# Ordering the reuse of the double-buffered gate/up product in the FFN stage of a hand-synchronised AdaLN transformer block

A Trainium2 kernel in raw Bass, reviewed for correctness before it was run.

## The reference

~~~python
import numpy as np
import jax
import jax.numpy as jnp
def _softmax(x, axis=-1):
    return jax.nn.softmax(x, axis=axis)
def _gelu(x):
    return jax.nn.gelu(x, approximate=True)
def _silu(x):
    return jax.nn.silu(x)
def _sigmoid(x):
    return jax.nn.sigmoid(x)
def _layernorm(x, axis=-1, eps=1e-05):
    m = jnp.mean(x, axis=axis, keepdims=True)
    v = jnp.var(x, axis=axis, keepdims=True)
    return (x - m) / jnp.sqrt(v + eps)
def _scatter_add(tgt, idx, src, axis=0):
    return tgt.at[idx].add(src)
def _segment_sum(src, seg, n):
    return jax.ops.segment_sum(src, seg, n)
kernel_name = 'mk_adaln_d1_jaxref_r8_479349'
def setup_inputs(seed: int=0):
    np.random.seed(seed)
    _w = jnp.asarray
    def _L0_attn_setup():
        import jax, jax.numpy as jnp
        import numpy as np
        B, S, H = (4, 256, 256)
        key = jax.random.key(seed)
        k1, k2, k3 = jax.random.split(key, 3)
        xav_qkv = float(np.sqrt(6.0 / (H + 3 * H)))
        xav_out = float(np.sqrt(6.0 / (H + H)))
        return {'hidden_states': jax.random.normal(k1, (B, S, H), dtype=jnp.float32), 'w_qkv': jax.random.uniform(k2, (3 * H, H), minval=-xav_qkv, maxval=xav_qkv, dtype=jnp.float32), 'b_qkv': jnp.zeros((3 * H,), dtype=jnp.float32), 'w_out': jax.random.uniform(k3, (H, H), minval=-xav_out, maxval=xav_out, dtype=jnp.float32), 'b_out': jnp.zeros((H,), dtype=jnp.float32)}
    _L0_attn_in = _L0_attn_setup()
    def _L0_ffn_setup():
        import jax, jax.numpy as jnp
        import numpy as np
        GROUP_SIZE = 64
        def ternary_quant(w_fp32, g=GROUP_SIZE):
            w = w_fp32.astype(jnp.bfloat16)
            w_g = w.reshape(-1, g)
            scale = jnp.clip(jnp.mean(jnp.abs(w_g), axis=-1, keepdims=True), 1e-08, None)
            q = jnp.clip(jnp.round(w_g / scale), -1, 1)
            w_hat = (q * scale).reshape(w.shape)
            return w + jax.lax.stop_gradient(w_hat - w)
        def rms_norm(x):
            eps = jnp.finfo(x.dtype).eps.astype(jnp.float32)
            xf = x.astype(jnp.float32)
            inv = jax.lax.rsqrt(jnp.mean(xf * xf, axis=-1, keepdims=True) + eps)
            return (xf * inv).astype(x.dtype)
        key = jax.random.key(seed)
        k1, k2, k3 = jax.random.split(key, 3)
        B, S, D = (2, 256, 256)
        H = 4 * D
        x = jax.random.normal(k1, (B, S, D), dtype=jnp.float32).astype(jnp.bfloat16)
        w_gate_up = jax.random.normal(k2, (2 * H, D), dtype=jnp.float32) * 0.02
        w_proj = jax.random.normal(k3, (D, H), dtype=jnp.float32) * 0.02
        return {'x': x, 'w_gate_up': w_gate_up, 'w_proj': w_proj}
    _L0_ffn_in = _L0_ffn_setup()
    _L0_c = _w((lambda *s: np.random.randn(*s).astype(np.float32) * 0.05)(2, 256))
    _L0_wmod = _w((lambda *s: np.random.randn(*s).astype(np.float32) * 0.05)(256, 6 * 256) * 256 ** (-0.5))
    _d = {'L0_attn_hidden_states': _L0_attn_in['hidden_states'], 'L0_attn_w_qkv': _L0_attn_in['w_qkv'], 'L0_attn_b_qkv': _L0_attn_in['b_qkv'], 'L0_attn_w_out': _L0_attn_in['w_out'], 'L0_attn_b_out': _L0_attn_in['b_out'], 'L0_ffn_w_gate_up': _L0_ffn_in['w_gate_up'], 'L0_ffn_w_proj': _L0_ffn_in['w_proj'], 'L0_c': _L0_c, 'L0_wmod': _L0_wmod}
    _x0 = _d['L0_attn_hidden_states']
    _d['L0_attn_hidden_states'] = jax.random.normal(jax.random.fold_in(jax.random.key(seed), 1), (2, 512, 256), dtype=_x0.dtype)
    del _x0
    return _d
def reference(L0_attn_hidden_states, L0_attn_w_qkv, L0_attn_b_qkv, L0_attn_w_out, L0_attn_b_out, L0_ffn_w_gate_up, L0_ffn_w_proj, L0_c, L0_wmod):
    def _L0_attn_ref(hidden_states, w_qkv, b_qkv, w_out, b_out):
        import jax, jax.numpy as jnp
        import numpy as np
        B, S, H = (4, 256, 256)
        Bc, Sc, Hc = hidden_states.shape
        scaling = jnp.sqrt(jnp.asarray(Hc, hidden_states.dtype))
        qkv = jnp.einsum('bsh,oh->bso', hidden_states, w_qkv) + b_qkv
        q, k, v = jnp.split(qkv, 3, axis=-1)
        scores = jnp.einsum('bqh,bkh->bqk', q, k) / scaling
        probs = jax.nn.softmax(scores, axis=-1)
        context = jnp.einsum('bqk,bkh->bqh', probs, v)
        out = jnp.einsum('bsh,oh->bso', context, w_out) + b_out
        return out
    def _L0_ffn_ref(x, w_gate_up, w_proj):
        import jax, jax.numpy as jnp
        import numpy as np
        GROUP_SIZE = 64
        def ternary_quant(w_fp32, g=GROUP_SIZE):
            w = w_fp32.astype(jnp.bfloat16)
            w_g = w.reshape(-1, g)
            scale = jnp.clip(jnp.mean(jnp.abs(w_g), axis=-1, keepdims=True), 1e-08, None)
            q = jnp.clip(jnp.round(w_g / scale), -1, 1)
            w_hat = (q * scale).reshape(w.shape)
            return w + jax.lax.stop_gradient(w_hat - w)
        def rms_norm(x):
            eps = jnp.finfo(x.dtype).eps.astype(jnp.float32)
            xf = x.astype(jnp.float32)
            inv = jax.lax.rsqrt(jnp.mean(xf * xf, axis=-1, keepdims=True) + eps)
            return (xf * inv).astype(x.dtype)
        wq_gu = ternary_quant(w_gate_up)
        gu = jnp.einsum('bsd,hd->bsh', x, wq_gu)
        gate, up = jnp.split(gu, 2, axis=-1)
        h = jax.nn.silu(gate) * up
        hn = rms_norm(h)
        wq_p = ternary_quant(w_proj)
        return jnp.einsum('bsh,dh->bsd', hn, wq_p)
    x = L0_attn_hidden_states
    mod = (_silu(L0_c) @ L0_wmod).reshape(L0_c.shape[0], 6, 1, -1)
    sa, ca, ga, sb, cb, gb = (mod[:, 0], mod[:, 1], mod[:, 2], mod[:, 3], mod[:, 4], mod[:, 5])
    ga = (2 * (ga >= 0) - 1) * jnp.maximum(jnp.abs(ga), 0.25)
    gb = (2 * (gb >= 0) - 1) * jnp.maximum(jnp.abs(gb), 0.25)
    h = _layernorm(x, axis=-1) * (1 + ca) + sa
    x = x + ga * _L0_attn_ref(h, L0_attn_w_qkv, L0_attn_b_qkv, L0_attn_w_out, L0_attn_b_out)
    h = _layernorm(x, axis=-1) * (1 + cb) + sb
    x = x + gb * _L0_ffn_ref(h, L0_ffn_w_gate_up, L0_ffn_w_proj)
    return x
_drawn_inputs = setup_inputs
def setup_inputs(seed=0):
    import zlib
    import numpy as np
    out = dict(_drawn_inputs(seed))
    spreads = {'L0_attn_b_qkv': (0.0, 0.333), 'L0_attn_b_out': (0.0, 0.338)}
    factors = {}
    for name, (base, spread) in spreads.items():
        noise = np.random.default_rng([zlib.crc32(name.encode()), seed]).standard_normal(out[name].shape)
        drawn = base * np.exp(spread * noise) if base else spread * noise
        out[name] = jnp.asarray(drawn.astype(out[name].dtype))
    for name, factor in factors.items():
        out[name] = (out[name] * factor).astype(out[name].dtype)
    return out
~~~

## The kernel before

This version failed with a data race:

~~~text
RaceCondition: Single-core race (core 0)
WRITE(g32) without proper synchronization with prior op READ(g32) which is DVE instruction #185, but this WRITE is only synchronized with DVE instructions through #183.
Prior Instruction I-787 : DVE TensorTensor wait:S[s_ghi]>=1 out=[dt.float32r@glo_set:[[8192, 128], [1, 512]]] in=[dt.float32@g32_set:[[1024, 128], [1, 512]], dt.float32@ghi_set:[[8192, 128], [1, 512]]] op=AluOpType.subtract  update:S[s_glo]++1
Current Instruction I-792 : DVE TensorTensor wait:S[s_sq]>=1 out=[dt.float32@g32_set:[[1024, 128], [1, 512]]] in=[dt.float32@bank2_set:[[512, 128], [1, 512]], dt.float32@sg_set:[[1024, 128], [1, 512]]] op=AluOpType.mult  update:S[s_g]++1
~~~

~~~python
import concourse.bass as bass
from concourse import mybir
from contextlib import ExitStack
F32 = mybir.dt.float32
F32R = mybir.dt.float32r
BF16 = mybir.dt.bfloat16
FP16 = mybir.dt.float16
ALU = mybir.AluOpType
ACT = mybir.ActivationFunctionType
AX = mybir.AxisListType
P = 128
B, S, D = 2, 512, 256
HID = 4 * D
TB = S // P
NT = B * TB
DC = D // P
HT = HID // P
GROUP = 64
CH = 1024
NG = CH // GROUP
GU_CHUNKS = 2 * HID * D // (P * CH)
PR_CHUNKS = D * HID // (P * CH)
NCH = GU_CHUNKS + PR_CHUNKS
CT = HT // PR_CHUNKS
STAGE = 4
SCALE = 1.0 / 16.0
LN_EPS = 1e-5
RMS_EPS = 2.0 ** -23
MIN_SCALE = 1.0011717677116394e-08
MAGIC = 1.5 * 2.0 ** 23
SPLIT = 1.0 + 2.0 ** -9
SA, CA, GA, SB, CB, GB = range(6)
QORDER = [0, 2, 1, 3, 4, 5]
BLOCKS = [(0, 0), (0, 1), (1, 0), (1, 1)]
HIDDEN = [(c, b, t) for c, b in BLOCKS for t in range(CT)]
_ORDER = [
    ("cols", 6), ("zT", 0, 0, 4), ("zT", 0, 1, 5), ("modA", 6), ("A", 0), ("woT", 7), ("vecs", 1),
    ("T", 0, 0, 2), ("T", 0, 1, 3), ("M", 0), ("small", 6), ("V", 0, 6), ("V", 1, 7), ("V", 2, 6),
    ("V", 3, 7), ("gaB", 4), ("gcbB", 5), ("S", 0, 0), ("S", 1, 1), ("zT", 1, 0, 4), ("zT", 1, 1, 5),
    ("T", 1, 0, 2), ("T", 1, 1, 3), ("V", 4, 6), ("V", 5, 7), ("V", 6, 6), ("V", 7, 7),
]
def _attention_order():
    out = []
    for n in range(NT):
        out.append(("PT", n, 2 + n % 2))
        if n + 2 < NT:
            out.append(("S", n + 2, n % 2))
        out.append(("PV", n, 6 + n % 2))
        if n == 1:
            out += [("modB", 4), ("gbB", 5)]
        if n in (4, 6):
            out.append(("wT", QORDER[(n - 4) // 2], 5))
        if n == 5:
            out += [("z2T", 0, 0, 4)]
            out += [("z2T", 0, 1, 5)]
    return out
_ORDER += _attention_order()
def _ffn_order():
    out, u = [], 0
    for k, (c, b) in enumerate(BLOCKS):
        for t in range(CT):
            out += [("gate", u, u % 2), ("up", u, 2 + u % 2)]
            if k == 0 and t == 1:
                out += [("z2T", 1, 0, 4), ("z2T", 1, 1, 5)]
            if k == 1 and t in (1, 3):
                out.append(("wT", QORDER[2 + t // 2], 5 - t // 2))
            if k == 2 and t in (1, 3):
                out.append(("wT", QORDER[4 + t // 2], 5 - t // 2))
            u += 1
    out.append(("ms", 0, 4))
    out += [("Y", i, 6 + i % 2) for i in range(TB)]
    out.append(("ms", 1, 5))
    out += [("Y", i, 6 + i % 2) for i in range(TB, NT)]
    return out
_ORDER += _ffn_order()
USES, BEFORE, _last = {}, {}, {}
for _u in _ORDER:
    _bank, _use = _u[-1], _u[:-1]
    USES[_use] = (_bank, sum(1 for _b, _ in USES.values() if _b == _bank))
    if _bank in _last:
        BEFORE[_use] = _last[_bank]
    _last[_bank] = _use
def build(nc, x_d, wqkv_d, bqkv_d, wout_d, bout_d, wgu_d, wpr_d, c_d, wmod_d, out_d):
    ctx = ExitStack()
    with ctx:
        attention = ExitStack()
        def sb(name, shape, dt=F32, scope=ctx):
            return scope.enter_context(nc.sbuf_tensor(name, shape, dt))
        def sem(name):
            return ctx.enter_context(nc.semaphore(name))
        x = sb("x", [P, NT, D])
        z = sb("z", [P, NT, D])
        ident = sb("ident", [P, P])
        identb = sb("identb", [P, P], BF16)
        ones = sb("ones", [P, P])
        rows = sb("rows", [6, D])
        cols = sb("cols_sb", [P, 2, DC, 6])
        ec = sb("ec", [P, 2, B])
        e1 = sb("e1", [P, 2, B])
        rc = sb("rc", [P, 2, B])
        sc = sb("sc", [P, 2, B])
        modc = sb("modc", [P, 6, DC, B])
        gabs = sb("gabs", [P, DC, B])
        gsgn = sb("gsgn", [P, DC, B])
        cbo = sb("cbo", [P, DC])
        gcb = sb("gcb", [P, DC, B])
        diag = sb("diag", [P, 4, P])
        diag2 = sb("diag2", [P, 4, P])
        gaB = sb("gaB_sb", [P, B, D])
        gcbB = sb("gcbB_sb", [P, B, D])
        gbB = sb("gbB_sb", [P, B, D])
        uk = sb("uk", [P, DC])
        bqr = sb("bqr", [P, 2, P])
        bqbk = sb("bqbk", [P, 1])
        cqs = sb("cqs", [P, NT])
        stats = sb("stats", [P, NT, 6])
        mv = sb("mv", [P, NT, 2])
        stats2 = sb("stats2", [P, NT, 6])
        mv2 = sb("mv2", [P, NT, 2])
        ve = sb("ve", [P, NT])
        ve2 = sb("ve2", [P, NT])
        rstd = sb("rstd", [P, NT])
        rstd2 = sb("rstd2", [P, NT])
        nhalf = sb("nhalf", [P, NT])
        rowmax = sb("rowmax", [P, NT])
        smax = sb("smax", [P, NT])
        nbias = sb("nbias", [P, NT])
        rsum = sb("rsum", [P, NT])
        rinv = sb("rinv", [P, NT])
        msq = sb("msq", [P, NT])
        rms = sb("rms", [P, NT])
        raw = sb("raw", [P, STAGE, CH])
        wq = sb("wq", [P, NCH, CH], BF16)
        gsum = sb("gsum", [P, NCH, NG])
        gscale = sb("gscale", [P, NCH, NG], BF16)
        gsplit = sb("gsplit", [P, NCH, NG])
        ginv = sb("ginv", [P, NCH, NG])
        ratio = sb("ratio", [P, CH], FP16)
        tern = sb("tern", [P, CH], BF16)
        ternc = sb("ternc", [P, CH], BF16)
        what = sb("what", [P, CH], BF16)
        diff = sb("diff", [P, CH], BF16)
        wguT = sb("wguT", [P, GU_CHUNKS, DC, CT, P], F32R)
        wprT = sb("wprT", [P, HT, D], F32R)
        h2 = sb("h2", [P, DC, S])
        h2hi = sb("h2hi", [P, DC, B, S], F32R)
        h2lo = sb("h2lo", [P, DC, B, S], F32R)
        wqkv = sb("wqkv", [P, 3, 2, D], scope=attention)
        wout = sb("wout", [P, DC, D], scope=attention)
        wmod = sb("wmod", [P, 2, 6 * D], scope=attention)
        woT = sb("woT_sb", [P, 2, D], scope=attention)
        A = sb("A_sb", [P, DC, D], scope=attention)
        M = sb("M_sb", [P, DC, D + 2], scope=attention)
        hT = sb("hT", [P, DC, B, S], scope=attention)
        TT = sb("TT", [P, DC, B, S], scope=attention)
        V = sb("V_sb", [P, NT, D], scope=attention)
        prob = sb("prob", [P, 2, S], scope=attention)
        probT = sb("probT", [P, 2, TB, P], scope=attention)
        attention.close()
        ghi = sb("ghi", [P, B, HT, S], F32R)
        glo = sb("glo", [P, B, HT, S], F32R)
        sg = sb("sg", [P, 2, S])
        g32 = sb("g32", [P, 2, S])
        sq = sb("sq", [P, 2, S])
        acc = sb("acc", [P, B, S])
        y = sb("y", [P, 2, D])
        bank = [ctx.enter_context(nc.psum_tensor(f"bank{k}", [P, 512], F32)) for k in range(8)]
        bank_written = [sem(f"bank_written{k}") for k in range(8)]
        d_rows = sem("d_rows")
        d_x = [sem(f"d_x{k}") for k in range(2 * B)]
        d_wqk, d_wv, d_wout = sem("d_wqk"), sem("d_wv"), sem("d_wout")
        d_modA, d_modB = sem("d_modA"), sem("d_modB")
        d_w = [sem(f"d_w{k}") for k in range(NCH)]
        d_out = sem("d_out")
        s_const = sem("s_const")
        s_pool = sem("s_pool")
        s_dve = sem("s_dve")
        s_cols = sem("s_cols")
        s_ec = sem("s_ec")
        s_sc = sem("s_sc")
        s_bqr = sem("s_bqr")
        s_mv = sem("s_mv")
        s_rstd = sem("s_rstd")
        s_z = sem("s_z")
        s_mod = sem("s_mod")
        s_cbo = sem("s_cbo")
        s_res = sem("s_res")
        s_y = sem("s_y")
        s_modA = sem("s_modA")
        s_modB = sem("s_modB")
        s_A = sem("s_A")
        s_woT = sem("s_woT")
        s_M = sem("s_M")
        s_vecs = sem("s_vecs")
        s_diag = sem("s_diag")
        s_B = sem("s_B")
        s_hT = sem("s_hT")
        s_T = sem("s_T")
        s_V = sem("s_V")
        s_xb = sem("s_xb")
        s_nb = sem("s_nb")
        s_prob = sem("s_prob")
        s_probT = sem("s_probT")
        s_mv2 = sem("s_mv2")
        s_rstd2 = sem("s_rstd2")
        s_z2 = sem("s_z2")
        s_h2 = sem("s_h2")
        s_hi = sem("s_hi")
        s_lo = sem("s_lo")
        s_cast = sem("s_cast")
        s_wq = sem("s_wq")
        s_wT = sem("s_wT")
        s_sg = sem("s_sg")
        s_g = sem("s_g")
        s_ghi = sem("s_ghi")
        s_glo = sem("s_glo")
        s_sq = sem("s_sq")
        s_acc = sem("s_acc")
        s_msq = sem("s_msq")
        s_rms = sem("s_rms")
        s_out = sem("s_out")
        def written(eng, *use):
            k, n = USES[use]
            eng.wait_ge(bank_written[k], n + 1)
            return bank[k]
        def reader_done(name, *at):
            if name in ("S", "PT", "PV", "V", "gate", "up", "Y", "ms"):
                return {"S": s_prob, "PT": s_probT, "PV": s_res, "V": s_V, "gate": s_sg, "up": s_g,
                        "Y": s_y, "ms": s_msq}[name], at[0] + 1
            if name in ("zT", "T", "z2T"):
                return {"zT": s_hT, "T": s_T, "z2T": s_h2}[name], DC * at[0] + at[1] + 1
            if name == "wT":
                return s_wT, QORDER.index(at[0]) + 1
            return {"cols": (s_cols, 1), "modA": (s_mod, 1), "modB": (s_mod, 2), "A": (s_A, 1),
                    "woT": (s_woT, 1), "vecs": (s_vecs, 1), "M": (s_M, 1), "small": (s_cbo, 1),
                    "gaB": (s_B, 1), "gcbB": (s_B, 2), "gbB": (s_B, 3)}[name]
        def added(u):
            return sum(1 for c, b, t in HIDDEN[:u + 1] if c * CT + t)
        block = ctx.enter_context(nc.Block())
        @block.sync
        def _(sp):
            x_v = x_d.rearrange("b (p i) d -> b p (i d)", p=P)
            sp.dma_start(rows[0:2, :], c_d).then_inc(d_rows, 16)
            sp.dma_start(rows[2:5, :], bqkv_d.rearrange("(r d) -> r d", r=3)).then_inc(d_rows, 16)
            sp.dma_start(rows[5:6, :], bout_d.rearrange("(r d) -> r d", r=1)).then_inc(d_rows, 16)
            def load_x(b):
                for half in range(2):
                    i = TB // 2 * half
                    sp.dma_start(x[:, b * TB + i:b * TB + i + 2, :].rearrange("p i d -> p (i d)"),
                                 x_v[b, :, i * D:(i + 2) * D]).then_inc(d_x[2 * b + half], 16)
            load_x(0)
            wmod_v = wmod_d.rearrange("(p k) n -> p k n", p=P)
            wqkv_v = wqkv_d.rearrange("(m p j) d -> p m (j d)", m=3, p=P)
            wqkv_s = wqkv[:, :, :, :].rearrange("p m j d -> p m (j d)")
            sp.dma_start(wmod[:, :, 0:3 * D], wmod_v[:, :, 0:3 * D]).then_inc(d_modA, 16)
            sp.dma_start(wqkv_s[:, 0:2, :], wqkv_v[:, 0:2, :]).then_inc(d_wqk, 16)
            sp.dma_start(wqkv_s[:, 2, :], wqkv_v[:, 2, :]).then_inc(d_wv, 16)
            sp.dma_start(wout[:, :, :], wout_d.rearrange("(o p) d -> p o d", p=P)).then_inc(d_wout, 16)
            load_x(1)
            sp.dma_start(wmod[:, :, 3 * D:6 * D], wmod_v[:, :, 3 * D:6 * D]).then_inc(d_modB, 16)
            gu_v = wgu_d.rearrange("(c p t) d -> c p (t d)", p=P, t=CT)
            pr_v = wpr_d.rearrange("(o p) h -> o p h", p=P)
            for k, c in enumerate(QORDER):
                if k >= STAGE:
                    sp.wait_ge(s_cast, k - STAGE + 1)
                src = gu_v[c] if c < GU_CHUNKS else pr_v[c - GU_CHUNKS]
                sp.dma_start(raw[:, k % STAGE, :], src).then_inc(d_w[k], 16)
            out_v = out_d.rearrange("b (p i) d -> b p (i d)", p=P)
            for n in range(0, NT, 2):
                sp.wait_ge(s_out, n + 2)
                b, i = n // TB, n % TB
                sp.dma_start(out_v[b, :, i * D:(i + 2) * D],
                             x[:, n:n + 2, :].rearrange("p i d -> p (i d)")).then_inc(d_out, 16)
            sp.wait_ge(d_out, 16 * NT // 2)
        @block.gpsimd
        def _(pool):
            pool.memset(ident[:, :], 0.0).then_inc(s_pool, 1)
            pool.memset(ones[:, :], 1.0).then_inc(s_const, 1)
            pool.memset(nhalf[:, :], -0.5).then_inc(s_const, 1)
            pool.wait_ge(s_pool, 1)
            pool.affine_select(out=ident[:, :], in_=ident[:, :], compare_op=ALU.not_equal, fill=1.0,
                               base=0, pattern=[[-1, P]], channel_multiplier=1).then_inc(s_pool, 1)
            pool.wait_ge(s_pool, 2)
            pool.tensor_scalar(identb[:, :], ident[:, :], 1.0, None, ALU.mult).then_inc(s_const, 1)
            chain = [2]
            def link(ins):
                chain[0] += 1
                ins.then_inc(s_pool, 1)
                pool.wait_ge(s_pool, chain[0])
            pool.wait_ge(s_const, 3)
            def rstd_of(b):
                t = slice(b * TB, b * TB + TB)
                pool.wait_ge(s_mv, b + 1)
                link(pool.tensor_scalar(ve[:, t], mv[:, t, 1], LN_EPS, None, ALU.add))
                pool.tensor_tensor(rstd[:, t], ve[:, t], nhalf[:, t], ALU.pow).then_inc(s_rstd, 1)
            def add_bias(n):
                pool.wait_ge(s_B, 2)
                pool.wait_ge(s_z, n + 1)
                pool.tensor_tensor(x[:, n, :], x[:, n, :], gcbB[:, n // TB, :], ALU.add).then_inc(s_xb, 1)
            def cast(k):
                pool.wait_ge(d_w[k], 16)
                pool.tensor_scalar(wq[:, QORDER[k], :], raw[:, k % STAGE, :], 1.0, None,
                                   ALU.mult).then_inc(s_cast, 1)
            def rstd2_of(n):
                pool.wait_ge(s_mv2, n + 1)
                link(pool.tensor_scalar(ve2[:, n:n + 1], mv2[:, n, 1:2], LN_EPS, None, ALU.add))
                pool.tensor_tensor(rstd2[:, n:n + 1], ve2[:, n:n + 1], nhalf[:, n:n + 1],
                                   ALU.pow).then_inc(s_rstd2, 1)
            def upper(b):
                for dc in range(DC):
                    pool.wait_ge(s_h2, DC * b + dc + 1)
                    pool.tensor_scalar(h2hi[:, dc, b, :], h2[:, dc, :], 1.0, None, ALU.mult).then_inc(s_hi, 1)
            rstd_of(0)
            rstd_of(1)
            for n in range(TB):
                add_bias(n)
            cast(0)
            for n in range(TB, NT):
                add_bias(n)
            cast(1)
            for n in range(NT):
                rstd2_of(n)
                if n == 1:
                    cast(2)
                if n == 2:
                    cast(3)
                if n == TB:
                    upper(0)
                if n == TB + 1:
                    cast(4)
                if n == TB + 2:
                    cast(5)
            upper(1)
            for u, (c, b, t) in enumerate(HIDDEN):
                if c * CT + t == 0:
                    continue
                pool.wait_ge(s_sq, u + 1)
                ins = pool.tensor_tensor(acc[:, b, :], acc[:, b, :], sq[:, u % 2, :], ALU.add)
                ins.then_inc(s_acc, 1)
                pool.wait_ge(s_acc, added(u))
            for b in range(B):
                t = slice(b * TB, b * TB + TB)
                pool.wait_ge(s_msq, b + 1)
                pool.tensor_tensor(rms[:, t], msq[:, t], nhalf[:, t], ALU.pow).then_inc(s_rms, 1)
        @block.scalar
        def _(act):
            act.wait_ge(s_cols, 1)
            act.activation(ec[:, :, :], cols[:, 0, :, 0:2], ACT.Exp, scale=-1.0).then_inc(s_ec, 1)
            def h_chunk(b, dc):
                ps = written(act, "zT", b, dc)
                if b == 0 and dc == 0:
                    act.wait_ge(s_modA, 1)
                ins = act.activation(hT[:, dc, b, :], ps[:, :], ACT.Identity, bias=modc[:, SA, dc, b:b + 1],
                                     scale=modc[:, CA, dc, b:b + 1])
                ins.then_inc(s_hT, 1)
            def t_chunk(b, dc):
                ps = written(act, "T", b, dc)
                if b == 0 and dc == 0:
                    act.wait_ge(s_vecs, 1)
                ins = act.activation(TT[:, dc, b, :], ps[:, :], ACT.Identity, bias=uk[:, dc:dc + 1])
                ins.then_inc(s_T, 1)
            def spread(name, dst):
                ps = written(act, name)
                ins = act.activation(dst[:, :, :].rearrange("p b d -> p (b d)"), ps[:, :], ACT.Copy)
                ins.then_inc(s_B, 1)
            def exponentials(n):
                ps = written(act, "S", n)
                act.wait_ge(s_nb, n + 1)
                if n >= 2:
                    written(act, "PT", n - 2)
                ins = act.activation(prob[:, n % 2, :], ps[:, :], ACT.Exp, bias=nbias[:, n:n + 1],
                                     scale=SCALE, accum_out=rsum[:, n:n + 1])
                ins.then_inc(s_prob, 1)
            def prob_t(n):
                ps = written(act, "PT", n)
                if n >= 2:
                    written(act, "PV", n - 2)
                ins = act.activation(probT[:, n % 2, :, :].rearrange("p k q -> p (k q)"), ps[:, :], ACT.Copy)
                ins.then_inc(s_probT, 1)
            def h2_chunk(b, dc):
                ps = written(act, "z2T", b, dc)
                if b == 0 and dc == 0:
                    act.wait_ge(s_modB, 1)
                if b == 1:
                    act.wait_ge(s_lo, dc + 1)
                ins = act.activation(h2[:, dc, :], ps[:, :], ACT.Identity, bias=modc[:, SB, dc, b:b + 1],
                                     scale=modc[:, CB, dc, b:b + 1])
                ins.then_inc(s_h2, 1)
            def w_t(c):
                ps = written(act, "wT", c)[:, :].bitcast(BF16)
                if c < GU_CHUNKS:
                    dst = wguT[:, c, :, :, :].rearrange("p d t h -> p (d t h)")
                    ins = act.activation(dst, ps, ACT.Copy)
                else:
                    oc = c - GU_CHUNKS
                    ins = act.activation(wprT[:, :, oc * P:(oc + 1) * P],
                                         ps.rearrange("p (h o) -> p h o", h=HT), ACT.Copy)
                ins.then_inc(s_wT, 1)
            h_chunk(0, 0)
            h_chunk(0, 1)
            ps = written(act, "woT")
            ins = act.activation(woT[:, :, :].rearrange("p j o -> p (j o)"), ps[:, :], ACT.Copy)
            ins.then_inc(s_woT, 1)
            t_chunk(0, 0)
            t_chunk(0, 1)
            ps = written(act, "M")
            ins = act.activation(M[:, :, 0:D], ps[:, :].rearrange("p (c o) -> p c o", c=DC), ACT.Copy)
            ins.then_inc(s_M, 1)
            spread("gaB", gaB)
            spread("gcbB", gcbB)
            h_chunk(1, 0)
            h_chunk(1, 1)
            exponentials(0)
            t_chunk(1, 0)
            t_chunk(1, 1)
            exponentials(1)
            for n in range(NT):
                prob_t(n)
                if n + 2 < NT:
                    exponentials(n + 2)
                if n == 2:
                    spread("gbB", gbB)
                if n in (5, 7):
                    w_t(QORDER[(n - 5) // 2])
                if n == 6:
                    h2_chunk(0, 0)
                    h2_chunk(0, 1)
            def silu(u):
                ps = written(act, "gate", u)
                if u >= 2:
                    act.wait_ge(s_g, u - 1)
                ins = act.activation(sg[:, u % 2, :], ps[:, :], ACT.Silu)
                ins.then_inc(s_sg, 1)
            def halves(u):
                c, b, t = HIDDEN[u]
                act.wait_ge(s_g, u + 1)
                act.activation(ghi[:, b, c * CT + t, :], g32[:, u % 2, :], ACT.Copy).then_inc(s_ghi, 1)
                if c * CT + t == 0:
                    dst = acc[:, b, :]
                else:
                    dst = sq[:, u % 2, :]
                    if u >= 4:
                        act.wait_ge(s_acc, added(u - 2))
                act.activation(dst, g32[:, u % 2, :], ACT.Square).then_inc(s_sq, 1)
            silu(0)
            for u in range(1, len(HIDDEN) + 1):
                if u < len(HIDDEN):
                    silu(u)
                if u == 3:
                    h2_chunk(1, 0)
                    h2_chunk(1, 1)
                if u in (6, 8, 10, 12):
                    w_t(QORDER[2 + (u - 6) // 2])
                halves(u - 1)
        @block.vector
        def _(dve):
            chain = [0]
            def link(ins):
                chain[0] += 1
                ins.then_inc(s_dve, 1)
                dve.wait_ge(s_dve, chain[0])
            def stats_of(b):
                for i in range(TB):
                    n = b * TB + i
                    if i % 2 == 0:
                        dve.wait_ge(d_x[2 * b + i // 2], 16)
                    last = dve.bn_stats(stats[:, n, :], x[:, n, :])
                link(last)
                for n in range(b * TB, b * TB + TB):
                    last = dve.bn_aggr(mv[:, n, :], stats[:, n, :])
                last.then_inc(s_mv, 1)
            def normalise(b):
                dve.wait_ge(s_rstd, b + 1)
                for n in range(b * TB, b * TB + TB):
                    dve.tensor_scalar(z[:, n, :], x[:, n, :], mv[:, n, 0:1], rstd[:, n:n + 1],
                                      ALU.subtract, ALU.mult).then_inc(s_z, 1)
            def gate(j):
                link(dve.scalar_tensor_tensor(gabs[:, :, :], modc[:, j, :, :], -1.0, modc[:, j, :, :],
                                              ALU.mult, ALU.max))
                link(dve.tensor_scalar(gabs[:, :, :], gabs[:, :, :], 0.25, None, ALU.max))
                link(dve.tensor_scalar(gsgn[:, :, :], modc[:, j, :, :], 0.0, 2.0, ALU.is_ge, ALU.mult))
                link(dve.scalar_tensor_tensor(modc[:, j, :, :], gsgn[:, :, :], -1.0, gabs[:, :, :],
                                              ALU.add, ALU.mult))
            def diagonals(dst, src):
                for b in range(B):
                    for oc in range(DC):
                        last = dve.tensor_scalar(dst[:, b * DC + oc, :], ident[:, :], src[:, oc, b:b + 1],
                                                 None, ALU.mult)
                last.then_inc(s_diag, 1)
            def values(n):
                ps = written(dve, "V", n)
                if n == 0:
                    dve.wait_ge(s_B, 1)
                dve.tensor_scalar(cqs[:, n:n + 1], ps[:, D:D + 1], bqbk[:, 0:1], SCALE, ALU.add, ALU.mult)
                ins = dve.tensor_tensor(V[:, n, :], ps[:, 0:D], gaB[:, n // TB, :], ALU.mult)
                ins.then_inc(s_V, 1)
            def maximum(n):
                ps = written(dve, "S", n)
                link(dve.reduce_max(rowmax[:, n:n + 1], ps[:, :], AX.X))
                link(dve.tensor_scalar(smax[:, n:n + 1], rowmax[:, n:n + 1], SCALE, cqs[:, n:n + 1],
                                       ALU.mult, ALU.add))
                dve.tensor_scalar(nbias[:, n:n + 1], smax[:, n:n + 1], -1.0, cqs[:, n:n + 1],
                                  ALU.mult, ALU.add).then_inc(s_nb, 1)
            def residual(n):
                dve.wait_ge(s_prob, n + 1)
                link(dve.reciprocal(rinv[:, n:n + 1], rsum[:, n:n + 1]))
                ps = written(dve, "PV", n)
                dve.wait_ge(s_xb, n + 1)
                ins = dve.scalar_tensor_tensor(x[:, n, :], ps[:, 0:D], rinv[:, n:n + 1], x[:, n, :],
                                               ALU.mult, ALU.add)
                ins.then_inc(s_res, 1)
                dve.wait_ge(s_res, n + 1)
                link(dve.bn_stats(stats2[:, n, :], x[:, n, :]))
                dve.bn_aggr(mv2[:, n, :], stats2[:, n, :]).then_inc(s_mv2, 1)
            def normalise2(n):
                dve.wait_ge(s_rstd2, n + 1)
                dve.tensor_scalar(z[:, n, :], x[:, n, :], mv2[:, n, 0:1], rstd2[:, n:n + 1],
                                  ALU.subtract, ALU.mult).then_inc(s_z2, 1)
            def ternary(k, part):
                c = QORDER[k]
                w = wq[:, c, :]
                wg = w.rearrange("p (g n) -> p g n", n=GROUP)
                def each(v):
                    return v[:, c, :].unsqueeze(2).to_broadcast([P, NG, GROUP])
                if part == 0:
                    dve.wait_ge(s_cast, k + 1)
                    link(dve.tensor_reduce(gsum[:, c, :], wg, AX.X, ALU.add, apply_absolute_value=True))
                    link(dve.tensor_scalar(gscale[:, c, :], gsum[:, c, :], 1.0 / GROUP, MIN_SCALE,
                                           ALU.mult, ALU.max))
                    link(dve.tensor_scalar(gsplit[:, c, :], gscale[:, c, :], SPLIT, None, ALU.mult))
                    link(dve.reciprocal(ginv[:, c, :], gsplit[:, c, :]))
                    link(dve.tensor_tensor(ratio[:, :].rearrange("p (g n) -> p g n", n=GROUP), wg,
                                           each(ginv), ALU.mult))
                else:
                    link(dve.tensor_scalar(tern[:, :], ratio[:, :], MAGIC, MAGIC, ALU.add, ALU.subtract))
                    link(dve.tensor_scalar(ternc[:, :], tern[:, :], 1.0, -1.0, ALU.min, ALU.max))
                    link(dve.tensor_tensor(what[:, :].rearrange("p (g n) -> p g n", n=GROUP),
                                           ternc[:, :].rearrange("p (g n) -> p g n", n=GROUP),
                                           each(gscale), ALU.mult))
                    link(dve.tensor_tensor(diff[:, :], what[:, :], w, ALU.subtract))
                    dve.tensor_tensor(w, w, diff[:, :], ALU.add).then_inc(s_wq, 1)
            def lower(b):
                for dc in range(DC):
                    dve.wait_ge(s_hi, DC * b + dc + 1)
                    dve.tensor_tensor(h2lo[:, dc, b, :], h2[:, dc, :], h2hi[:, dc, b, :].bitcast(F32),
                                      ALU.subtract).then_inc(s_lo, 1)
            ps = written(dve, "cols")
            ins = dve.tensor_copy(cols[:, :, :, :].rearrange("p a k r -> p (a k r)"), ps[:, 0:24])
            ins.then_inc(s_cols, 1)
            dve.wait_ge(s_ec, 1)
            link(dve.tensor_scalar(e1[:, :, :], ec[:, :, :], 1.0, None, ALU.add))
            link(dve.reciprocal(rc[:, :, :], e1[:, :, :]))
            dve.tensor_tensor(sc[:, :, :], cols[:, 0, :, 0:2], rc[:, :, :], ALU.mult).then_inc(s_sc, 1)
            dve.tensor_copy(bqr[:, :, :], cols[:, 0, :, 2:3].to_broadcast([P, 2, P])).then_inc(s_bqr, 1)
            stats_of(0)
            normalise(0)
            ps = written(dve, "modA")
            ins = dve.tensor_copy(modc[:, 0:3, :, :].rearrange("p j c b -> p (j c b)"), ps[:, 0:12])
            ins.then_inc(s_mod, 1)
            dve.wait_ge(s_mod, 1)
            dve.tensor_scalar(modc[:, CA, :, :], modc[:, CA, :, :], 1.0, None, ALU.add).then_inc(s_modA, 1)
            ps = written(dve, "A")
            ins = dve.tensor_copy(A[:, :, :].rearrange("p c e -> p (c e)"), ps[:, :])
            ins.then_inc(s_A, 1)
            gate(GA)
            diagonals(diag, modc[:, GA, :, :])
            ps = written(dve, "vecs")
            dve.tensor_copy(uk[:, :], ps[:, 0:2])
            dve.tensor_copy(M[:, :, D:D + 1].rearrange("p c o -> p (c o)"), ps[:, 2:4])
            ins = dve.tensor_copy(bqbk[:, :], ps[:, 4:5])
            ins.then_inc(s_vecs, 1)
            ps = written(dve, "small")
            ins = dve.tensor_tensor(cbo[:, :], ps[:, 0:DC], cols[:, 1, :, 5], ALU.add)
            ins.then_inc(s_cbo, 1)
            dve.wait_ge(s_cbo, 1)
            for oc in range(DC):
                last = dve.tensor_scalar(gcb[:, oc, :], modc[:, GA, oc, :], cbo[:, oc:oc + 1], None, ALU.mult)
            link(last)
            diagonals(diag2, gcb[:, :, :])
            stats_of(1)
            normalise(1)
            for n in range(TB):
                values(n)
            maximum(0)
            maximum(1)
            for n in range(TB, NT):
                values(n)
            for n in range(NT):
                if n + 2 < NT and n:
                    maximum(n + 1)
                if n + 2 == NT:
                    maximum(n + 1)
                if n == 1:
                    ps = written(dve, "modB")
                    ins = dve.tensor_copy(modc[:, 3:6, :, :].rearrange("p j c b -> p (j c b)"), ps[:, 0:12])
                    ins.then_inc(s_mod, 1)
                    dve.wait_ge(s_mod, 2)
                    dve.tensor_scalar(modc[:, CB, :, :], modc[:, CB, :, :], 1.0, None, ALU.add)\
                       .then_inc(s_modB, 1)
                    gate(GB)
                    dve.wait_ge(s_B, 1)
                    diagonals(diag, modc[:, GB, :, :])
                if n >= 1:
                    ternary((n - 1) // 2, (n - 1) % 2)
                residual(n)
                if n >= 1:
                    normalise2(n - 1)
                if n == 6:
                    lower(0)
            normalise2(NT - 1)
            ternary(3, 1)
            def product(u):
                ps = written(dve, "up", u)
                dve.wait_ge(s_sg, u + 1)
                if u >= 2:
                    dve.wait_ge(s_ghi, u - 1)
                    dve.wait_ge(s_sq, u - 1)
                ins = dve.tensor_tensor(g32[:, u % 2, :], ps[:, :], sg[:, u % 2, :], ALU.mult)
                ins.then_inc(s_g, 1)
            def rest(u):
                c, b, t = HIDDEN[u]
                dve.wait_ge(s_ghi, u + 1)
                dve.tensor_tensor(glo[:, b, c * CT + t, :], g32[:, u % 2, :],
                                  ghi[:, b, c * CT + t, :].bitcast(F32), ALU.subtract).then_inc(s_glo, 1)
            product(0)
            for u in range(1, len(HIDDEN) + 1):
                if u < len(HIDDEN):
                    product(u)
                if u == 3:
                    lower(1)
                rest(u - 1)
                if u in (4, 5, 6, 7):
                    ternary(4 + (u - 4) // 2, u % 2)
            for b in range(B):
                ps = written(dve, "ms", b)
                ins = dve.tensor_scalar(msq[:, b * TB:b * TB + TB], ps[:, 0:TB], 1.0 / HID, RMS_EPS,
                                        ALU.mult, ALU.add)
                ins.then_inc(s_msq, 1)
                for i in range(TB):
                    n = b * TB + i
                    ps = written(dve, "Y", n)
                    if i == 0:
                        dve.wait_ge(s_rms, b + 1)
                    ins = dve.scalar_tensor_tensor(y[:, n % 2, :], ps[:, 0:D], rms[:, n:n + 1], gbB[:, b, :],
                                                   ALU.mult, ALU.mult)
                    ins.then_inc(s_y, 1)
                    dve.wait_ge(s_y, n + 1)
                    dve.tensor_tensor(x[:, n, :], x[:, n, :], y[:, n % 2, :], ALU.add).then_inc(s_out, 1)
        @block.tensor
        def _(pe):
            def take(*use):
                k, n = USES[use]
                if n:
                    pe.wait_ge(*reader_done(*BEFORE[use]))
                return bank[k]
            def done(ins, *use):
                ins.then_inc(bank_written[USES[use][0]], 1)
            def z_t(name, b, dc, ready):
                ps = take(name, b, dc)
                for i in range(TB):
                    pe.wait_ge(ready, b * TB + i + 1)
                    ins = pe.transpose(ps[:, i * P:(i + 1) * P], z[:, b * TB + i, dc * P:(dc + 1) * P],
                                       ident[:, :])
                done(ins, name, b, dc)
            def modulation(name, first):
                ps = take(name)
                for s in range(3 * DC):
                    col = first * D + s * P
                    for k in range(2):
                        ins = pe.matmul(ps[:, s * B:s * B + B], wmod[:, k, col:col + P], sc[:, k, :],
                                        start=(k == 0), stop=(k == 1))
                done(ins, name)
            def q_keys(b, ec_):
                ps = take("T", b, ec_)
                for dc in range(DC):
                    pe.wait_ge(s_hT, DC * b + dc + 1)
                    ins = pe.matmul(ps[:, :], A[:, dc, ec_ * P:(ec_ + 1) * P], hT[:, dc, b, :],
                                    start=(dc == 0), stop=(dc == DC - 1))
                done(ins, "T", b, ec_)
            def values(n):
                b, i = n // TB, n % TB
                ps = take("V", n)
                for dc in range(DC):
                    ins = pe.matmul(ps[:, 0:D + 1], hT[:, dc, b, i * P:(i + 1) * P], M[:, dc, 0:D + 1],
                                    start=(dc == 0), stop=(dc == DC - 1))
                done(ins, "V", n)
            def spread(name, src, k):
                ps = take(name)
                pe.wait_ge(s_diag, k)
                ins = pe.matmul(ps[:, :], ones[:, :], src[:, :, :].rearrange("p s q -> p (s q)"),
                                start=True, stop=True)
                done(ins, name)
            def scores(n):
                b, i = n // TB, n % TB
                ps = take("S", n)
                pe.wait_ge(s_T, DC * (b + 1))
                for dc in range(DC):
                    ins = pe.matmul(ps[:, :], TT[:, dc, b, i * P:(i + 1) * P], hT[:, dc, b, :],
                                    start=(dc == 0), stop=(dc == DC - 1))
                done(ins, "S", n)
            def prob_t(n):
                ps = take("PT", n)
                pe.wait_ge(s_prob, n + 1)
                for k in range(TB):
                    ins = pe.transpose(ps[:, k * P:(k + 1) * P], prob[:, n % 2, k * P:(k + 1) * P], ident[:, :])
                done(ins, "PT", n)
            def context(n):
                b = n // TB
                ps = take("PV", n)
                pe.wait_ge(s_probT, n + 1)
                pe.wait_ge(s_V, TB * (b + 1))
                for k in range(TB):
                    ins = pe.matmul(ps[:, 0:D], probT[:, n % 2, k, :], V[:, b * TB + k, :],
                                    start=(k == 0), stop=(k == TB - 1))
                done(ins, "PV", n)
            def w_t(c):
                ps = take("wT", c)[:, :].bitcast(BF16)
                pe.wait_ge(s_wq, QORDER.index(c) + 1)
                for j in range(CH // P):
                    if c < GU_CHUNKS:
                        dc, t = j // CT, j % CT
                        src = wq[:, c, t * D + dc * P:t * D + (dc + 1) * P]
                    else:
                        half, t = j // CT, j % CT
                        src = wq[:, c, half * P * CT + t:(half + 1) * P * CT:CT]
                    ins = pe.transpose(ps[:, j * P:(j + 1) * P], src, identb[:, :])
                done(ins, "wT", c)
            pe.wait_ge(s_const, 3)
            pe.wait_ge(d_rows, 48)
            ps = take("cols")
            for a in range(2):
                for k in range(2):
                    src = rows[:, k:D:2] if a == 0 else rows[:, k * P:(k + 1) * P]
                    ins = pe.transpose(ps[:, (2 * a + k) * 6:(2 * a + k) * 6 + 6], src, ident[0:6, 0:6])
            done(ins, "cols")
            z_t("zT", 0, 0, s_z)
            z_t("zT", 0, 1, s_z)
            pe.wait_ge(s_sc, 1)
            pe.wait_ge(d_modA, 16)
            modulation("modA", 0)
            ps = take("A")
            pe.wait_ge(d_wqk, 16)
            for dc in range(DC):
                for j in range(2):
                    ins = pe.matmul(ps[:, dc * D:(dc + 1) * D], wqkv[:, 0, j, dc * P:(dc + 1) * P],
                                    wqkv[:, 1, j, :], start=(j == 0), stop=(j == 1))
            done(ins, "A")
            ps = take("woT")
            pe.wait_ge(d_wout, 16)
            for j in range(2):
                for oc in range(DC):
                    ins = pe.transpose(ps[:, j * D + oc * P:j * D + (oc + 1) * P], wout[:, oc, j:D:2],
                                       ident[:, :])
            done(ins, "woT")
            ps = take("vecs")
            for v, (m, r) in enumerate(((1, 2), (0, 3))):
                for dc in range(DC):
                    for j in range(2):
                        pe.matmul(ps[:, 2 * v + dc:2 * v + dc + 1], wqkv[:, m, j, dc * P:(dc + 1) * P],
                                  cols[:, 0, j, r:r + 1], start=(j == 0), stop=(j == 1))
            pe.wait_ge(s_bqr, 1)
            for j in range(2):
                ins = pe.matmul(ps[:, 4:5], bqr[:, j, :], cols[:, 0, j, 3:4], start=(j == 0), stop=(j == 1))
            done(ins, "vecs")
            pe.wait_ge(s_A, 1)
            q_keys(0, 0)
            q_keys(0, 1)
            ps = take("M")
            pe.wait_ge(d_wv, 16)
            pe.wait_ge(s_woT, 1)
            for dc in range(DC):
                for j in range(2):
                    ins = pe.matmul(ps[:, dc * D:(dc + 1) * D], wqkv[:, 2, j, dc * P:(dc + 1) * P],
                                    woT[:, j, :], start=(j == 0), stop=(j == 1))
            done(ins, "M")
            ps = take("small")
            for oc in range(DC):
                for j in range(2):
                    ins = pe.matmul(ps[:, oc:oc + 1], woT[:, j, oc * P:(oc + 1) * P], cols[:, 0, j, 4:5],
                                    start=(j == 0), stop=(j == 1))
            done(ins, "small")
            pe.wait_ge(s_M, 1)
            pe.wait_ge(s_vecs, 1)
            for n in range(2):
                values(n)
            spread("gaB", diag, 1)
            values(2)
            values(3)
            spread("gcbB", diag2, 2)
            scores(0)
            scores(1)
            z_t("zT", 1, 0, s_z)
            z_t("zT", 1, 1, s_z)
            q_keys(1, 0)
            q_keys(1, 1)
            for n in range(TB, NT):
                values(n)
            for n in range(NT):
                prob_t(n)
                if n + 2 < NT:
                    scores(n + 2)
                context(n)
                if n == 1:
                    pe.wait_ge(d_modB, 16)
                    modulation("modB", 3)
                    spread("gbB", diag, 3)
                if n in (4, 6):
                    w_t(QORDER[(n - 4) // 2])
                if n == 5:
                    z_t("z2T", 0, 0, s_z2)
                    z_t("z2T", 0, 1, s_z2)
            def hidden(name, u, c, b, t):
                ps = take(name, u)
                for dc in range(DC):
                    for h, half in enumerate((h2hi, h2lo)):
                        ins = pe.matmul(ps[:, :], wguT[:, c, dc, t, :], half[:, dc, b, :],
                                        start=(dc == 0 and h == 0), stop=(dc == DC - 1 and h == 1))
                done(ins, name, u)
            for u, (c, b, t) in enumerate(HIDDEN):
                if t == 0:
                    if b == 0:
                        pe.wait_ge(s_wT, 2 * c + 2)
                    if c == 0:
                        pe.wait_ge(s_lo, DC * (b + 1))
                hidden("gate", u, c, b, t)
                hidden("up", u, c + PR_CHUNKS, b, t)
                if u == 1:
                    z_t("z2T", 1, 0, s_z2)
                    z_t("z2T", 1, 1, s_z2)
                if u in (5, 7, 9, 11):
                    w_t(QORDER[2 + (u - 5) // 2])
            pe.wait_ge(s_wT, NCH)
            last_of = [max(u for u, h in enumerate(HIDDEN) if h[1] == b) for b in range(B)]
            for b in range(B):
                ps = take("ms", b)
                pe.wait_ge(s_acc, added(last_of[b]))
                for i in range(TB):
                    ins = pe.matmul(ps[:, i:i + 1], acc[:, b, i * P:(i + 1) * P], ones[:, 0:1],
                                    start=True, stop=True)
                done(ins, "ms", b)
                pe.wait_ge(s_glo, last_of[b] + 1)
                for i in range(TB):
                    n = b * TB + i
                    ps = take("Y", n)
                    for ht in range(HT):
                        for h, half in enumerate((ghi, glo)):
                            ins = pe.matmul(ps[:, 0:D], half[:, b, ht, i * P:(i + 1) * P], wprT[:, ht, :],
                                            start=(ht == 0 and h == 0), stop=(ht == HT - 1 and h == 1))
                    done(ins, "Y", n)
_INS = ["L0_attn_hidden_states", "L0_attn_w_qkv", "L0_attn_b_qkv", "L0_attn_w_out", "L0_attn_b_out",
        "L0_ffn_w_gate_up", "L0_ffn_w_proj", "L0_c", "L0_wmod"]
_OUT = ((B, S, D), "float32")
def kernel(**inputs):
    import numpy as _np
    import concourse.bacc as _bacc
    from concourse import mybir as _mybir
    from concourse.bass_utils import run_bass_kernel_spmd as _run
    nc = _bacc.Bacc("TRN2", target_bir_lowering=False, num_devices=1)
    arrays, args = {}, []
    for name in _INS:
        a = _np.ascontiguousarray(inputs[name])
        arrays[f"in_{name}"] = a
        args.append(nc.dram_tensor(f"in_{name}", a.shape, _mybir.dt.from_np(a.dtype), kind="ExternalInput").ap())
    out = nc.dram_tensor("out", _OUT[0], _mybir.dt.from_np(_np.dtype(_OUT[1])), kind="ExternalOutput").ap()
    build(nc, *args, out)
    r = _run(nc, [arrays], core_ids=[0])
    return r.results[0]["out"]
~~~

## The change

The FFN loop forms silu(gate)·up in a two-slot buffer `g32`. ScalarE reads each slot for the rounded high half and the square, and VectorE reads it for the low half. The change makes `product(u)` also wait on `s_glo`, so that a slot is rewritten only after the low-half subtraction of two trips earlier has completed. All three readers of `g32` are then covered by semaphores, while two slots stay in flight.

~~~diff
--- before.py
+++ after.py
@@ -614,8 +614,9 @@
                 dve.wait_ge(s_sg, u + 1)
                 if u >= 2:
                     dve.wait_ge(s_ghi, u - 1)
                     dve.wait_ge(s_sq, u - 1)
+                    dve.wait_ge(s_glo, u - 1)
                 ins = dve.tensor_tensor(g32[:, u % 2, :], ps[:, :], sg[:, u % 2, :], ALU.mult)
                 ins.then_inc(s_g, 1)
             def rest(u):
                 c, b, t = HIDDEN[u]
~~~

## The check

The check is the build for the chip, then a run in the instruction-level simulator with its race detector on. The run must end, and the outputs must be finite and agree with the reference within bounds. The ways it can end:

A. it passes
B. a data race: two accesses to the same memory (SBUF, PSUM or DRAM) that nothing orders, a PSUM bank conflict among them
C. a semaphore race: a wait that different increments can meet, or an increment or clear that is not ordered with a wait and can change what the wait sees
D. deadlock or hang: instructions wait on each other for ever, whether the build finds the cycle, the simulator stops, or the run times out
E. NaN or inf turns up in an output or on the way
F. wrong values: finite, but they differ from the reference by more than the check allows
G. a read of memory that was never written or still holds another tile's data, or an access out of bounds
H. the build refuses the kernel: no space, an operand or instruction that the hardware rules do not allow, or a check of the builder such as low-precision accumulation
I. the chip stops the program with an error

## The review, before the run

**The changed wait.** `product(u)` rewrites `g32[:, u % 2, :]`, last used at trip u-2.
- Its readers are the two activations of `halves(u-2)`, covered by `s_ghi` and `s_sq` at u-1, and `rest(u-2)` on VectorE itself.
- `rest(0..u-2)` gives u-1 increments of `s_glo`, so `dve.wait_ge(s_glo, u - 1)` is exact.
- Trip u issues `product(u)` before `rest(u-1)`, so `rest(u-2)` is already issued and the wait cannot block its own engine.
- The race report above shows that program order on VectorE does not make this pair of accesses safe for the detector, so a wait or an explicit drain is needed. The reported race is closed.

The earlier report came at u=2 (`S[s_sq]>=1`). Nothing later in the FFN has been exercised, so the other buffers need tracing.

**Safe by tracing.**
- `sg`: `silu(u)` waits for `s_g` at u-1.
- Gate and up banks: PE waits for `s_sg` and `s_g` at u-1 through `BEFORE`.
- `h2`: the second batch waits for `s_lo`, which follows `s_hi`, so both readers are done.
- `ghi` and `glo` overlay the attention tensors. Every attention read by PE precedes gate 0 in PE order, and gate 0 precedes these writes through `bank_written` and `s_sg`.
- `acc`: ScalarE writes it at u=0 and u=4. GpSimd first adds after `s_sq` reaches 2 and 6.
- `ternary` scratch: each step but the last is linked through `s_dve`, and the last one's read of `diff` is covered by later linked steps.

**`sq`, two slots, written by ScalarE and read by GpSimd.** GpSimd's add for trip u waits `s_sq >= u+1`, reads `sq[:, u % 2, :]` and increments `s_acc`. The writer's guard is `if u >= 4: act.wait_ge(s_acc, added(u - 2))`.
- u=0 goes to `acc`.
- u=1 is the first use of slot 1, and u=2 is the first use of slot 0.
- u=3 reuses slot 1, which GpSimd reads for u=1. The guard is false at u=3, so there is no wait for `s_acc >= 1`.
- u=4 goes to `acc`. u=5 waits for `added(3)` = 3 and u=6 for `added(4)` = 3, which are sufficient.

An indirect order at u=3 could still save it. `halves(3)` waits `s_g >= 4`. `product(3)` waits on `up`, `s_sg`, `s_ghi`, `s_sq` and the new `s_glo`, and none of these comes from GpSimd's add.

The preceding `silu(4)` waits for gate 4. PE issues gate 4 after `s_lo >= 4`, which follows `upper(1)` on GpSimd. The add for u=1 is the instruction after `upper(1)`, so that chain stops one instruction short. Before the u=3 write, `s_acc` is the only semaphore that publishes the add, and ScalarE first waits on it at u=5.

The Square write into `sq[:, 1, :]` at u=3 and GpSimd's read for u=1 are therefore unordered. In likely timing the read finishes first, but the detector judges by synchronisation, as its previous message shows. If the write came first, the read would be flagged instead, because GpSimd waited only for `s_sq >= 2`.

**A second fault, later.** At u=8 PE waits `s_wT >= 2*c+2` = 4 before gate 8. ScalarE has published `wT` indices 0 and 1 in attention and index 2 at its trip 6, so the count is 3. Index 3 is at trip 8, after `silu(8)`, which waits for gate 8. That is a cycle between PE and ScalarE.

It was already present when the previous version stopped on a race at u=2, so the build does not refuse it and races are raised during the run. The u=3 race is reached before u=8.

**Others.** Allocation, shapes and dtypes are untouched and built before. Each semaphore has its increments from one engine or from fully counted DMAs. The numerics are not reached.

**Least trust:** the `if u >= 4` guard on `sq` in `halves`.

Chances: A 1%, B 89%, C 1%, D 7%, E 0.3%, F 0.7%, G 0.3%, H 0.5%, I 0.2%.

Forecast: B

## The result

The version failed with a data race.

~~~text
RaceCondition: Single-core race (core 0)
WRITE(sq) without proper synchronization with prior op READ(sq) which is Pool instruction #49, but this WRITE is only synchronized with Pool instructions through #48.
Prior Instruction I-178 :  PL TensorTensor wait:S[s_sq]>=2 out=[dt.float32@acc_set:[[1024, 128], [1, 512]]] in=[dt.float32@acc_set:[[1024, 128], [1, 512]], dt.float32@sq_set+512:[[1024, 128], [1, 512]]] op=AluOpType.add  update:S[s_acc]++1
Current Instruction I-346 : ACT Activation out=[dt.float32@sq_set+512:[[1024, 128], [1, 512]]] in=[dt.float32@g32_set+512:[[1024, 128], [1, 512]], 0, 1, 0] func=ActivationFunctionType.Square  update:S[s_sq]++1
~~~

## The repair

A later version passed the same check. Against the failing version:

~~~diff
--- before.py
+++ after.py
@@ -62,10 +62,8 @@
             out += [("gate", u, u % 2), ("up", u, 2 + u % 2)]
             if k == 0 and t == 1:
                 out += [("z2T", 1, 0, 4), ("z2T", 1, 1, 5)]
-            if k == 1 and t in (1, 3):
-                out.append(("wT", QORDER[2 + t // 2], 5 - t // 2))
-            if k == 2 and t in (1, 3):
-                out.append(("wT", QORDER[4 + t // 2], 5 - t // 2))
+            if u in (4, 6, 8, 10):
+                out.append(("wT", QORDER[2 + (u - 4) // 2], 5 - u // 2 % 2))
             u += 1
     out.append(("ms", 0, 4))
     out += [("Y", i, 6 + i % 2) for i in range(TB)]
@@ -439,18 +437,18 @@
                     dst = acc[:, b, :]
                 else:
                     dst = sq[:, u % 2, :]
-                    if u >= 4:
+                    if u >= 3:
                         act.wait_ge(s_acc, added(u - 2))
                 act.activation(dst, g32[:, u % 2, :], ACT.Square).then_inc(s_sq, 1)
             silu(0)
             for u in range(1, len(HIDDEN) + 1):
+                if u in (6, 8, 10, 12):
+                    w_t(QORDER[2 + (u - 6) // 2])
                 if u < len(HIDDEN):
                     silu(u)
                 if u == 3:
                     h2_chunk(1, 0)
                     h2_chunk(1, 1)
-                if u in (6, 8, 10, 12):
-                    w_t(QORDER[2 + (u - 6) // 2])
                 halves(u - 1)
         @block.vector
         def _(dve):
@@ -828,8 +826,8 @@
                 if u == 1:
                     z_t("z2T", 1, 0, s_z2)
                     z_t("z2T", 1, 1, s_z2)
-                if u in (5, 7, 9, 11):
-                    w_t(QORDER[2 + (u - 5) // 2])
+                if u in (4, 6, 8, 10):
+                    w_t(QORDER[2 + (u - 4) // 2])
             pe.wait_ge(s_wT, NCH)
             last_of = [max(u for u, h in enumerate(HIDDEN) if h[1] == b) for b in range(B)]
             for b in range(B):
~~~

## Which parts matter

Each of these was run through the same check:

- the repair without its part at lines 65 to 68 (from `if k == 1 and t in (1, 3):`) of the failing version: passed the check
- the repair without its part at lines 831 to 832 (from `if u in (5, 7, 9, 11):`) of the failing version: passed the check
- only the part of the repair at lines 442 to 442 (from `if u >= 4:`) of the failing version: deadlocked ("DeadlockException: Deadlock detected! / simulate(): machine quiescent with 6 timeline(s) still parked — deadlock: /   core 0 I-1439: parked on SemWait { wait: SyncWait { sync_type: semaphore, id: 162, ant_name: Some("s_wT"), wait_mode: sem_ge_imm, wait_value: Some(4), wait_reg: None }, receive_overhead_ns: 12 }")
- the repair without its part at lines 447 to 447 (from `if u < len(HIDDEN):`) of the failing version: deadlocked ("DeadlockException: Deadlock detected! / simulate(): machine quiescent with 6 timeline(s) still parked — deadlock: /   core 0 I-1431: parked on SemWait { wait: SyncWait { sync_type: semaphore, id: 162, ant_name: Some("s_wT"), wait_mode: sem_ge_imm, wait_value: Some(4), wait_reg: None }, receive_overhead_ns: 12 }")
- the repair without its part at lines 452 to 453 (from `if u in (6, 8, 10, 12):`) of the failing version: failed with a data race ("RaceCondition: Single-core race (core 0) / WRITE(wguT) without proper synchronization with prior op WRITE(wguT) which is Activation instruction #53, but this WRITE is only synchronized with Activation instructions through #47. / Prior Instruction I-355 : ACT Activation wait:S[bank_written5]>=9 out=[dt.float32r@wguT_set+1024:[[4096, 128], [1, 1024]]] in=[dt.bfloat16@bank5_set:[[1024, 128], [1, 1024]], 0, 1, 0] func=ActivationFunctionType.Copy  update:S[s_wT]++1")
- only the part of the repair at lines 65 to 68 (from `if k == 1 and t in (1, 3):`) of the failing version: failed with a data race, as before

## Why

**The race.** `sq` has two slots. ScalarE writes slot `u % 2` in `halves(u)`, and GpSimd reads it in the `acc` add for the same u. The only guard on reuse is `if u >= 4: act.wait_ge(s_acc, added(u - 2))`.

Hidden tiles 0 and 4 have `c * CT + t == 0` and go to `acc`, so slot 0 is first written at u=2. Slot 1 is written at u = 1, 3, 5 and so on. The write at u=3 reuses the slot that the add for u=1 reads, and at u=3 the guard is false. From u=5 the guard holds.

The message matches this count. The prior Pool op reads `sq_set+512`, which is slot 1, under `wait:S[s_sq]>=2`, which is `u + 1` for u=1. The current op is a `Square` into `sq_set+512`. The first such rewrite, and the only one with no `s_acc` wait, is u=3.

**Why the order ends at Pool #48.** ScalarE runs `silu(4)` before `halves(3)`. `silu(4)` waits for gate 4, which PE issues after `pe.wait_ge(s_lo, DC * (b + 1))`, that is `s_lo >= 4`. `lower(1)` raises `s_lo` to 4 after `upper(1)` on GpSimd. In GpSimd's code the add for u=1 directly follows `upper(1)`. Before this write, only `s_acc` publishes that add. GpSimd itself waits on it after the add, but no wait that ScalarE passes before this write depends on it.

**The cure for the race.** `if u >= 3` makes u=3 wait for `added(1)` = 1, which is that add's increment. Starting at 3 is exact, since u=2 is the first use of slot 0. The run with this part alone passed the race and stopped later. The wait is a real completion order, so it does not merely quiet the detector.

**A second fault behind it.** That run deadlocked at `s_wT` >= 4.
- PE at the top of u=8 (c=1, b=0) executes `pe.wait_ge(s_wT, 2 * c + 2)` and only then issues gate 8.
- ScalarE has raised `s_wT` twice in attention (n = 5, 7) and once in trip 6, which makes 3. The fourth `w_t` is in trip 8, after `silu(8)`.
- `silu(8)` waits for gate 8. PE therefore waits for a `w_t` that stands behind a wait for PE.

The tool names only the `s_wT` wait. The ScalarE half of the cycle is read from the code.

The repair places ScalarE's `w_t` before `silu(u)`. The insertion and the deletion belong together:
- Without the insertion, ScalarE's FFN loop has no `w_t` at all, and the run deadlocks on the same wait.
- Without the deletion, each tile is evacuated twice. The reported overlap is at `wguT_set+1024`, chunk c=1, which is `QORDER[2]`. Its two writes in trip 6 are not ordered.

**Parts that were not needed.** The repair passed without its change to the `_ORDER` list. The new rule gives the four `wT` uses the same banks (5, 4, 5, 4) in the same per-bank order, so `USES` and `BEFORE` do not change. It also passed without moving PE's transposes one trip earlier. Leaving out both together was not run, nor was the ScalarE move without the `u >= 3` line.

The `s_glo` wait in the reviewed change plays no part in either fault. It let the run get past the `g32` race.

## On a chip

By the code it could do harm: if GpSimd lags, the `Square` of u=3 replaces the data of u=1 before the add reads it, and the mean square for batch 0 is wrong. The Trainium skill's architecture page says engines synchronise only through semaphores and calls unsynchronised access to the same memory a real hazard. No chip run is shown, so how often the order would flip is open, and by the code the `s_wT` cycle would stop this version at u=8 in any case.

## The review in hindsight

The review named the fault and its letter. The deciding step was listing the trips that reuse each `sq` slot, with tiles 0 and 4 going to `acc`: "u=3 reuses slot 1, which GpSimd reads for u=1. The guard is false at u=3".

It then looked for an indirect order and followed `silu(4)`, gate 4, `s_lo` and `upper(1)` to "that chain stops one instruction short". The message's Pool #49 against #48 says the same.

It also worked out the `s_wT` cycle, with count 3 against a wait for 4, and placed it after the race. The run with only the `u >= 3` line stopped on that wait.

## What to carry to other kernels

When a double buffer skips some trips, list the trips that really write each slot and find the first reuse, then set the guard's threshold from that list. If a guard seems missing, follow the indirect semaphore chain to the exact last instruction it covers, since here it ended one instruction before the reader. Adding the wait that a race report asks for can let the run reach a further fault, so trace the remaining loop for races and for cycles where an engine's signal stands behind its own wait on the engine that needs it.
